# A change to a kernel

A Trainium2 kernel in raw Bass. Each change is traced through the code before it is run; then its result is given, and at the end why.

## The inputs

From the reference program:

~~~python
kernel_name = 'mk_macaron_d1_jaxref_r8_261d13'
~~~

The reference program's inputs, by name, type and shape:

~~~text
L0_attn_resid: float32 [4, 1024, 128]
L0_attn_W_Q: float32 [128, 16, 64]
L0_attn_W_K: float32 [128, 16, 64]
L0_attn_W_V: float32 [128, 16, 64]
L0_attn_W_out: float32 [64, 16, 128]
L0_attn_b_out: float32 [128]
L0_ffn_wqkv: float32 [2, 128, 1536]
L0_ffn_q_scale: float32 [2, 64]
L0_ffn_k_scale: float32 [2, 64]
L0_ffn_wo: float32 [2, 512, 128]
L0_ffn_ln_g: float32 [2, 128]
L0_ffn_ln_b: float32 [2, 128]
L0_ffn_w1: float32 [2, 128, 682]
L0_ffn_b1: float32 [2, 682]
L0_ffn_w2: float32 [2, 341, 128]
L0_ffn_b2: float32 [2, 128]
~~~

## The kernel

This version passes the check below. Parts that the changes do not touch are left out, as marked.

~~~python
from contextlib import ExitStack
import concourse.bass as bass
from concourse import mybir
F32 = mybir.dt.float32
BF16 = mybir.dt.bfloat16
ACT = mybir.ActivationFunctionType
ALU = mybir.AluOpType
AX = mybir.AxisListType
P = 128
BANK = 512
GROUP = BANK // P
LN_EPS = 1e-5
NORM_FLOOR = 1e-24
MASKED = -1e30
def build_program(nc, x_in, wq_t, wk_t, wv, w_out, b_out, wqkv, qk_scale, wo, ln_g, ln_b,
                  w1, b1, w2, b2, rot_cos, rot_sin, local_mask, not_first, causal_mask, identity,
                  out):
    B, TOKENS, DIM = x_in.shape
    T = TOKENS // P
    DEPTH, _, INNER3 = wqkv.shape
    INNER = INNER3 // 3
    DH = qk_scale.shape[3]
    HEADS = INNER // DH
    PAIRS = HEADS // 2
    HID = w2.shape[1]
    HC = (HID + P - 1) // P
    HROWS = [min(P, HID - P * j) for j in range(HC)]
    NT = DEPTH * T
    W = P // 2
    AH = wq_t.shape[1]
    ADH = wq_t.shape[0]
    APAIRS = AH // 2
    CAUSAL_SCALE = float(ADH) ** -0.5
    assert DIM == P and DH == W and ADH == W and B * P == BANK and INNER == BANK
    with ExitStack() as ctx:
        def sb(name, shape, dt=F32, at=ctx):
            return at.enter_context(nc.sbuf_tensor(name, shape, dt))
        def sem(name):
            return ctx.enter_context(nc.semaphore(name))
# ... lines 40 to 90 left out
        wq_sb = sb("wq_sb", [ADH, AH, P], at=causal)
        wk_sb = sb("wk_sb", [ADH, AH, P], at=causal)
        m_sb = sb("m_sb", [P, AH, P], at=causal)
# ... lines 94 to 108 left out
        def bank(name, n=1):
            return ctx.enter_context(nc.psum_tensor(name, [P, n * BANK], F32))
        ps_qk = bank("ps_qk", 2)
        ps_v = bank("ps_v")
        ps_t = bank("ps_t")
        ps_s = bank("ps_s", 2)
# ... lines 115 to 122 left out
        names = """bias_in ln_stats ln_aggr ln_veps ln_rstd ln_out
            a_copied a_turned h_lo h_ready qk_made v_made squared summed clamped normed_r qk_normed
            rot_sin_done rot_cos_done rotated q_turned k_turned q_ready k_kept k_ready v_kept v_ready
            s_made max_ready exp_done rinv_ready p_ready p_turned pt_ready z_made z_ready o_made
            y1_ready t1_made h2_lo h2_ready t2_made c_stats c_agg c_eps c_rstd hn_ready t3_made
            hn_t_ready w1_copied gv_made gelu_done u_done w2_made bias_added y2_done
            m_made m_ready ca_stats ca_aggr ca_veps ca_rstd ca_xn ca_turned ca_xn_t m_copied
            ca_proj ca_q_ready ca_v_ready ca_s ca_max ca_exp ca_pt ca_pt_dve ca_pt_act ca_pv
            ca_rinv_ready ca_r_made ca_rt_ready ca_z_ready ca_o ca_x_added""".split()
        S = {n: sem(n) for n in names}
        def wait(eng, s, n):
            if not isinstance(n, int) or n > 0:
                eng.wait_ge(s, n)
        def stack(eng, body):
            body(0, True, False, False, True)
            body(1, True, True, False, True)
            body(2, True, True, True, True)
            with eng.Fori(3, NT - 1) as i:
                body(i, True, True, True, True)
            body(NT - 1, True, True, True, False)
            body(NT, False, True, True, False)
            body(NT + 1, False, False, True, False)
        def pe_stack(pe, p):
            def turn_tile(i):
                step = NT * p + i
                pe.wait_ge(S["a_copied"], 16 * step + 16)
                wait(pe, S["v_ready"], step * B)
                for b in range(B):
                    mm = pe.transpose(ps_v[:, P * b:P * b + P], a_in[:, b, :], ident[:])
                mm.then_inc(S["a_turned"], 1)
            def body(i, a, b_, c, more):
                step = NT * p + i
                nA, nB, mC = step * B, (step - 1) * B, step - 2
                def scores(k):
                    pe.wait_ge(S["q_ready"], nB + k + 1)
                    pe.wait_ge(S["k_ready"], nB + k + 1)
                    wait(pe, S["exp_done"], nB + k)
                    if k == 0:
                        wait(pe, S["u_done"], (step - 2) * HC)
                    for g in range(HEADS // GROUP):
                        pe.matmul(ps_s[:, BANK * g:BANK * g + BANK], ident_bf[:],
                                  lmask[:, i - 1, :].unsqueeze(1).broadcast_to([P, GROUP, P]),
                                  start=True, stop=False, skip_group_check=True)
                    for h in range(HEADS):
                        keys = k_t[:, k, h // 2, :, :]
                        for w in range(2):
                            mm = pe.matmul(ps_s[W * w:W * w + W, P * h:P * h + P],
                                           q_t[:, k, h, W * w:W * w + W],
                                           keys[:, 0:2, :] if w else keys[:, 0:3:2, :],
                                           start=False, stop=True, skip_group_check=True)
                    mm.then_inc(S["s_made"], 1)
                def project_qk(k):
                    if k == 0:
                        pe.wait_ge(S["h_ready"], step + 1)
                        wait(pe, S["u_done"], (step - 2) * HC)
                    wait(pe, S["qk_normed"], nA + k)
                    for c_ in range(2):
                        mm = pe.matmul(ps_qk[:, INNER * c_:INNER * c_ + INNER], h_t[:, k, 0:P],
                                       wqkv_sb[:, i // T, INNER * c_:INNER * c_ + INNER],
                                       start=True, stop=True)
                    mm.then_inc(S["qk_made"], 1)
                def turn_probs(k):
                    pe.wait_ge(S["p_ready"], nB + k + 1)
                    wait(pe, S["y1_ready"], nB + k)
                    if a and k:
                        wait(pe, S["k_ready"], nA + k)
                    else:
                        wait(pe, S["k_ready"], min(nA, NT * (p + 1) * B) if isinstance(nA, int) else nA)
                    for h in range(HEADS):
                        dst = (ps_w, ps_z)[h // GROUP]
                        mm = pe.transpose(dst[:, P * (h % GROUP):P * (h % GROUP) + P],
                                          probs[:, k % 2, h, :], ident[:])
                    mm.then_inc(S["p_turned"], 1)
                def values(k):
                    pe.wait_ge(S["pt_ready"], nB + k + 1)
                    pe.wait_ge(S["v_ready"], nB + k + 1)
                    for h in range(HEADS):
                        r = W * (h % 2)
                        for w in range(2):
                            v = (v_mix, v_cur)[w]
                            mm = pe.matmul(ps_z[r:r + W, P * (h // 2) + W * w:P * (h // 2) + W * w + W],
                                           v[:, k, DH * h:DH * h + DH], probs_t[:, h, W * w:W * w + W],
                                           start=True, stop=True, skip_group_check=True)
                    mm.then_inc(S["z_made"], 1)
                def project_v(k):
                    wait(pe, S["v_ready"], nA + k)
                    pe.matmul(ps_v[:, :], h_t[:, k, 0:P], wqkv_sb[:, i // T, 2 * INNER:3 * INNER],
                              start=True, stop=True).then_inc(S["v_made"], 1)
# ... lines 211 to 224 left out
                def project_out(k):
                    pe.wait_ge(S["z_ready"], nB + k + 1)
                    for j in range(PAIRS):
                        mm = pe.matmul(ps_w[:, 0:P], z_t[:, j, :], wo_sb[:, (i - 1) // T, j, :],
                                       start=(j == 0), stop=(j == PAIRS - 1))
                    mm.then_inc(S["o_made"], 1)
                def c_turn(src, ready, need, made):
                    pe.wait_ge(S[ready], need)
                    for b in range(B):
                        mm = pe.transpose(ps_t[:, P * b:P * b + P], src[:, b, 0:P], ident[:])
                    mm.then_inc(S[made], 1)
# ... lines 236 to 251 left out
                def narrow():
                    if a:
                        pe.wait_ge(S["q_ready"], nA + B)
                    pe.wait_ge(S["u_done"], (mC + 1) * HC)
                    for b in range(B):
                        for j in range(HC):
                            mm = pe.matmul(ps_t[:, P * b:P * b + P], u_t[0:HROWS[j], j, P * b:P * b + P],
                                           w2_sb[0:HROWS[j], (i - 2) // T, j, :],
                                           start=(j == 0), stop=(j == HC - 1))
                    mm.then_inc(S["w2_made"], 1)
# ... lines 262 to 301 left out
            def shift(src, dst, lo_done, done, count, i):
                wait(act, S[done], count)
                sc.activation(dst[W:P, :, 0], dst[W:P, :, P], ACT.Copy, scale=notfirst[W:P, bass.ds(i, 1)])
                sc.copy(dst[0:W, :, 0:P], src[0:W, :].rearrange("p (b t) -> p b t", b=B))\
                  .then_inc(S[lo_done], 1)
                act.wait_ge(S[lo_done], count + 1)
                sc.copy(dst[W:P, :, 1:P + 1], src[W:P, :].rearrange("p (b t) -> p b t", b=B))\
                  .then_inc(S[done], 1)
            def shift_tile(i):
                act.wait_ge(S["a_turned"], NT * p + i + 1)
                shift(ps_v, h_t, "h_lo", "h_ready", NT * p + i, i)
# ... lines 313 to 315 left out
                def gelu(j):
                    two = (ps_s, ps_qk, ps_s)[j]
                    act.wait_ge(S["gv_made"], mC * HC + j + 1)
                    if j == 0:
                        wait(act, S["w2_made"], mC)
                    sc.activation(u_t[0:HROWS[j], j, :], two[0:HROWS[j], BANK:2 * BANK], ACT.Gelu,
                                  bias=b1_col[0:HROWS[j], bass.ds((i - 2) // T, 1), 1, j])\
                      .then_inc(S["gelu_done"], 1)
# ... lines 324 to 377 left out
                def gate(j):
                    two = (ps_s, ps_qk, ps_s)[j]
                    dve.wait_ge(S["gelu_done"], mC * HC + j + 1)
                    v.scalar_tensor_tensor(u_t[0:HROWS[j], j, :], two[0:HROWS[j], 0:BANK],
                                           b1_col[0:HROWS[j], bass.ds((i - 2) // T, 1), 0, j],
                                           u_t[0:HROWS[j], j, :], ALU.add, ALU.mult)\
                     .then_inc(S["u_done"], 1)
# ... lines 385 to 496 left out
        def pool_enter(pool, p):
            with pool.Fori(0, T) as t:
                n = T * p + t
                pool.wait_ge(S["ln_aggr"], n + 1)
                nc.gpsimd.tensor_tensor(veps[:, 0:B], mv[:, 0:B, 1], eps_t[:, 0:B], ALU.add)\
                  .then_inc(S["ln_veps"], 1)
                pool.wait_ge(S["ln_veps"], n + 1)
                nc.gpsimd.tensor_tensor(rstd[:, 0:B], veps[:, 0:B], minus_half[:, 0:B], ALU.pow)\
                  .then_inc(S["ln_rstd"], 1)
        def pool_stack(pool, p):
            g = nc.gpsimd
            def body(i, a, b_, c, more):
# ... lines 509 to 516 left out
                for k in range(B + 1):
                    if a and k:
                        pool.wait_ge(S["rot_cos_done"], nA + k)
                        g.tensor_tensor(qkr[:, :, :, :], qn[:, :, :, :], qkr[:, :, :, :], ALU.add)\
                         .then_inc(S["rotated"], 1)
                    if c and k == 1:
                        pool.wait_ge(S["c_agg"], mC + 1)
                        g.tensor_tensor(veps[:, 0:B], mv[:, 0:B, 1], eps_t[:, 0:B], ALU.add).then_inc(S["c_eps"], 1)
                        pool.wait_ge(S["c_eps"], mC + 1)
                        g.tensor_tensor(rstd[:, 0:B], veps[:, 0:B], minus_half[:, 0:B], ALU.pow)\
                         .then_inc(S["c_rstd"], 1)
                    if a and k < B:
                        pool.wait_ge(S["clamped"], nA + k + 1)
                        wait(pool, S["qk_normed"], nA + k)
                        g.tensor_tensor(rn[:, :], ss[:, :], minus_half[:, :], ALU.pow)\
                         .then_inc(S["normed_r"], 1)
                    if b_ and k < B:
                        pool.wait_ge(S["rinv_ready"], nB + k + 1)
                        g.tensor_tensor(probs[:, k % 2, :, :], probs[:, k % 2, :, :],
                                        rinv[:, k % 2, :].unsqueeze(2).broadcast_to([P, HEADS, P]),
                                        ALU.mult).then_inc(S["p_ready"], 1)
            stack(pool, body)
        HALF = T // 2
        UNITS = 2 * T
        assert HALF == GROUP and T * P == 2 * BANK
        def groups(i):
            return (i + GROUP) // GROUP
        def groups_before(i, h=0, g=0):
            return sum(2 * groups(m) for m in range(i)) + h * groups(i) + g
        EV = groups_before(T) // 2
        def causal(eng, start, pair_body, flush):
            with eng.Fori(0, B) as b:
                start(b, APAIRS * b)
                pair_body(b, 0, APAIRS * b, 0, True, False)
                with eng.Fori(0, (APAIRS - 2) // 2) as j:
                    pair_body(b, 2 * j + 1, APAIRS * b + 2 * j + 1, 1, True, True)
                    pair_body(b, 2 * j + 2, APAIRS * b + 2 * j + 2, 0, True, True)
                pair_body(b, APAIRS - 1, APAIRS * b + APAIRS - 1, 1, False, True)
                flush(b, APAIRS * b + APAIRS)
        def pe_causal(pe):
            pe.wait_ge(heads_loaded, 16 * 4)
            for h in range(AH):
                dst = (ps_qk, ps_s)[h // (2 * GROUP)]
                c0 = P * (h % (2 * GROUP))
                mm = pe.matmul(dst[:, c0:c0 + P], wq_sb[:, h, :], wk_sb[:, h, :], start=True, stop=True)
            mm.then_inc(S["m_made"], 1)
            def scores(n, par, i, h, tail):
                dst = (ps_qk, ps_s)[h]
                if i == 0:
                    pe.wait_ge(S["ca_q_ready"], 4 * n + 4)
                if i or tail:
                    pe.wait_ge(S["ca_exp"], UNITS * n + 2 * i + h - 1)
                keys = (i + 1) * P
                for c0 in range(0, keys, BANK):
                    c1 = min(keys, c0 + BANK)
                    pe.matmul(dst[:, c0:c1], qm[:, par, h, P * i:P * i + P], xn_t[:, c0:c1],
                              start=True, stop=c1 < keys, skip_group_check=True)
                pe.matmul(dst[:, P * i:P * i + P], ident_bf[:], cmask[:], start=False, stop=True,
                          skip_group_check=True).then_inc(S["ca_s"], 1)
            def turn(n, i, h):
                pe.wait_ge(S["ca_exp"], UNITS * n + 2 * i + h + 1)
                for g in range(groups(i)):
                    k = groups_before(i, h, g)
                    dst, read = ((ps_v, "ca_pt_dve"), (ps_t, "ca_pt_act"))[k % 2]
                    pe.wait_ge(S[read], EV * n + k // 2)
                    for kt in range(GROUP * g, min(i + 1, GROUP * g + GROUP)):
                        mm = pe.transpose(dst[:, P * (kt % GROUP):P * (kt % GROUP) + P],
                                          ca_p[:, i % 2, h, P * kt:P * kt + P], ident[:])
                    mm.then_inc(S["ca_pt"], 1)
            def values(n, par, i):
                k = groups_before(i + 1)
                pe.wait_ge(S["ca_pt_dve"], EV * n + (k + 1) // 2)
                pe.wait_ge(S["ca_pt_act"], EV * n + k // 2)
                if i == 0:
                    pe.wait_ge(S["ca_v_ready"], 2 * n + 2)
                if i % HALF == 0:
                    pe.wait_ge(S["ca_z_ready"], 2 * n + i // HALF)
                for kt in range(i + 1):
                    for h in range(2):
                        mm = pe.matmul(ps_z[W * h:W * h + W, P * (i % HALF):P * (i % HALF) + P],
                                       va[:, par, kt, W * h:W * h + W], ca_pt[:, i % 2, h, kt, :],
                                       start=(kt == 0), stop=(kt == i), skip_group_check=True)
                mm.then_inc(S["ca_pv"], 1)
            def spread_inverses(n, half):
                pe.wait_ge(S["ca_rinv_ready"], 2 * n + half + 1)
                for i in range(HALF * half, HALF * half + HALF):
                    mm = pe.transpose(ps_w[:, P * (i % HALF):P * (i % HALF) + P],
                                      ca_rinv[:, i % HALF, :, :], ident[:])
                mm.then_inc(S["ca_r_made"], 1)
            def project_out(n, pair, half):
                pe.wait_ge(S["ca_z_ready"], 2 * n + half + 1)
                for i in range(HALF):
                    mm = pe.matmul(ps_w[:, P * i:P * i + P], ca_z[:, P * i:P * i + P],
                                   wout_sb[:, pair, :], start=True, stop=True)
                mm.then_inc(S["ca_o"], 1)
            def project(n, pair, par, g):
                if g == 0:
                    pe.wait_ge(S["m_copied"], 16 * n + 16)
                if g < 4:
                    mm = pe.matmul(ps_w[:, :], m_cur[:, par, g // 2, :],
                                   xn_t[:, BANK * (g % 2):BANK * (g % 2) + BANK], start=True, stop=True)
                else:
                    for kt in range(GROUP * (g - 4), GROUP * (g - 3)):
                        mm = pe.matmul(ps_w[:, P * (kt % GROUP):P * (kt % GROUP) + P],
                                       xn_t[:, P * kt:P * kt + P],
                                       wv_sb[:, bass.ds(pair * P, P)], start=True, stop=True)
                mm.then_inc(S["ca_proj"], 1)
            def start(b, n):
                pe.wait_ge(S["m_ready"], 2)
                pe.wait_ge(S["ca_exp"], UNITS * n)
                pe.wait_ge(S["ca_xn"], b + 1)
                for t in range(T):
                    mm = pe.transpose(ps_qk[:, P * t:P * t + P], xn[:, t, :], ident[:])
                mm.then_inc(S["ca_turned"], 1)
                pe.wait_ge(S["ca_xn_t"], b + 1)
                for g in range(6):
                    if g == 0:
                        pe.wait_ge(S["ca_x_added"], 2 * n)
                    elif g < 5:
                        pe.wait_ge(S["ca_q_ready"], 4 * n + g)
                    else:
                        pe.wait_ge(S["ca_v_ready"], 2 * n + 1)
                    project(n, 0, 0, g)
            def pair_body(b, pair, n, par, ahead, tail):
                for i in range(T):
                    if i == 3 and ahead:
                        pe.wait_ge(S["ca_x_added"] if tail else S["ca_v_ready"], 2 * n if tail else 2 * n + 2)
                        project(n + 1, pair + 1, 1 - par, 0)
                    if i == 4 and ahead:
                        pe.wait_ge(S["ca_q_ready"], 4 * n + 5)
                        project(n + 1, pair + 1, 1 - par, 1)
                    for h in range(2):
                        scores(n, par, i, h, tail)
                        if i:
                            turn(n, i - 1, h)
                        elif tail:
                            turn(n - 1, T - 1, h)
                        if i == 7 and h == 0 and ahead:
                            pe.wait_ge(S["ca_q_ready"], 4 * n + 8)
                            project(n + 1, pair + 1, 1 - par, 4)
                    if i == 0 and tail:
                        values(n - 1, 1 - par, T - 2)
                    if i == 1 and tail:
                        values(n - 1, 1 - par, T - 1)
                        pe.wait_ge(S["ca_v_ready"], 2 * n + 2)
                        spread_inverses(n - 1, 1)
                    if i == 2 and tail:
                        project_out(n - 1, pair - 1, 1)
                    if i == 6:
                        project_out(n, pair, 0)
                    if i >= 2:
                        values(n, par, i - 2)
                    if i == 4 and ahead:
                        pe.wait_ge(S["ca_q_ready"], 4 * n + 6)
                        project(n + 1, pair + 1, 1 - par, 2)
                    if i == 5:
                        pe.wait_ge(S["ca_q_ready"] if ahead else S["ca_x_added"], 4 * n + 7 if ahead else 2 * n)
                        spread_inverses(n, 0)
                    if i == 6 and ahead:
                        pe.wait_ge(S["ca_x_added"], 2 * n + 1)
                        project(n + 1, pair + 1, 1 - par, 3)
                    if i == 7 and ahead:
                        pe.wait_ge(S["ca_v_ready"], 2 * n + 3)
                        project(n + 1, pair + 1, 1 - par, 5)
            def flush(b, n):
                for h in range(2):
                    turn(n - 1, T - 1, h)
                values(n - 1, 1, T - 2)
                values(n - 1, 1, T - 1)
                pe.wait_ge(S["ca_x_added"], 2 * n - 1)
                spread_inverses(n - 1, 1)
                project_out(n - 1, APAIRS - 1, 1)
            causal(pe, start, pair_body, flush)
        def act_causal(act):
            sc = nc.scalar
            act.wait_ge(S["m_made"], 1)
            sc.copy(m_sb[:, 0:2 * GROUP, :], ps_qk[:, :]).then_inc(S["m_ready"], 1)
            def evacuate(n, i, h):
                for g in range(groups(i)):
                    k = groups_before(i, h, g)
                    if k % 2:
                        act.wait_ge(S["ca_pt"], 2 * EV * n + k + 1)
                        k1 = min(i + 1, GROUP * g + GROUP)
                        sc.copy(ca_pt[:, i % 2, h, GROUP * g:k1, :], ps_t[:, 0:P * (k1 - GROUP * g)])\
                          .then_inc(S["ca_pt_act"], 1)
            def q_out(n, par, g):
                act.wait_ge(S["ca_proj"], 6 * n + g + 1)
                sc.activation(qm[:, par, g // 2, BANK * (g % 2):BANK * (g % 2) + BANK], ps_w[:, :],
                              ACT.Copy, scale=CAUSAL_SCALE).then_inc(S["ca_q_ready"], 1)
            def spread_out(n, half):
                act.wait_ge(S["ca_r_made"], 2 * n + half + 1)
                sc.copy(ca_rt[:, :], ps_w[:, :]).then_inc(S["ca_rt_ready"], 1)
            def start(b, n):
                act.wait_ge(S["ca_turned"], b + 1)
                sc.copy(xn_t[:, :], ps_qk[:, :]).then_inc(S["ca_xn_t"], 1)
                for g in range(4):
                    q_out(n, 0, g)
            def pair_body(b, pair, n, par, ahead, tail):
                for i in range(T):
                    for h in range(2):
                        act.wait_ge(S["ca_max"], UNITS * n + 2 * i + h + 1)
                        sc.activation(ca_p[:, i % 2, h, 0:(i + 1) * P], (ps_qk, ps_s)[h][:, 0:(i + 1) * P],
                                      ACT.Exp, bias=ca_nmax[:, par, i, h:h + 1],
                                      accum_out=ca_rsum[:, par, i, h:h + 1]).then_inc(S["ca_exp"], 1)
                        if i == 3 and h == 0 and ahead:
                            q_out(n + 1, 1 - par, 0)
                        if i == 4 and h == 0 and ahead:
                            q_out(n + 1, 1 - par, 1)
                        if i:
                            evacuate(n, i - 1, h)
                        elif tail:
                            evacuate(n - 1, T - 1, h)
                    if i == 1 and tail:
                        spread_out(n - 1, 1)
                    if i == 4 and ahead:
                        q_out(n + 1, 1 - par, 2)
                    if i == 5:
                        spread_out(n, 0)
                    if i == 6 and ahead:
                        q_out(n + 1, 1 - par, 3)
            def flush(b, n):
                for h in range(2):
                    evacuate(n - 1, T - 1, h)
                spread_out(n - 1, 1)
            causal(act, start, pair_body, flush)
        def dve_causal(dve):
            v = nc.vector
            dve.wait_ge(S["m_made"], 1)
            v.tensor_copy(m_sb[:, 2 * GROUP:AH, :], ps_s[:, :]).then_inc(S["m_ready"], 1)
            def evacuate(n, i, h):
                for g in range(groups(i)):
                    k = groups_before(i, h, g)
                    if k % 2 == 0:
                        dve.wait_ge(S["ca_pt"], 2 * EV * n + k + 1)
                        k1 = min(i + 1, GROUP * g + GROUP)
                        v.tensor_copy(ca_pt[:, i % 2, h, GROUP * g:k1, :], ps_v[:, 0:P * (k1 - GROUP * g)])\
                         .then_inc(S["ca_pt_dve"], 1)
            def v_out(n, par, g):
                dve.wait_ge(S["ca_proj"], 6 * n + g + 1)
                v.tensor_copy(va[:, par, GROUP * (g - 4):GROUP * (g - 3), :], ps_w[:, :])\
                 .then_inc(S["ca_v_ready"], 1)
            def invert(n, par, half):
                dve.wait_ge(S["ca_exp"], UNITS * n + UNITS // 2 * (half + 1))
                wait(dve, S["ca_r_made"], 2 * n + half)
                sums = ca_rsum[:, par, HALF * half:HALF * half + HALF, :]
                v.reciprocal(ca_rinv[:, :, :, :], sums.unsqueeze(3).broadcast_to([P, HALF, 2, W]))\
                 .then_inc(S["ca_rinv_ready"], 1)
            def z_out(n, half):
                dve.wait_ge(S["ca_rt_ready"], 2 * n + half + 1)
                dve.wait_ge(S["ca_pv"], T * n + HALF * (half + 1))
                v.tensor_tensor(ca_z[:, :], ps_z[:, :], ca_rt[:, :], ALU.mult).then_inc(S["ca_z_ready"], 1)
            def x_add(b, n, half):
                dve.wait_ge(S["ca_o"], 2 * n + half + 1)
                dve.wait_ge(S["ca_x_added"], 2 * n + half)
                tiles = x[:, bass.ds(b, 1), HALF * half:HALF * half + HALF, :]
                v.tensor_tensor(tiles, tiles, ps_w[:, :], ALU.add).then_inc(S["ca_x_added"], 1)
            def start(b, n):
                for t in range(T):
                    st = v.bn_stats(stats[:, t, :], x[:, bass.ds(b, 1), t, :])
                st.then_inc(S["ca_stats"], 1)
                dve.wait_ge(S["ca_stats"], b + 1)
                v.memset(spare[:, :], 0.0)
                for t in range(T):
                    st = v.bn_aggr(mv[:, t, :], stats[:, t, :])
                st.then_inc(S["ca_aggr"], 1)
                dve.wait_ge(S["ca_rstd"], b + 1)
                dve.wait_ge(S["ca_turned"], b)
                for t in range(T):
                    st = v.tensor_scalar(xn[:, t, :], x[:, bass.ds(b, 1), t, :], mv[:, t, 0:1],
                                         rstd[:, t:t + 1], ALU.subtract, ALU.mult)
                st.then_inc(S["ca_xn"], 1)
                for g in (4, 5):
                    v_out(n, 0, g)
            def pair_body(b, pair, n, par, ahead, tail):
                for i in range(T):
                    for h in range(2):
                        dve.wait_ge(S["ca_s"], UNITS * n + 2 * i + h + 1)
                        v.tensor_reduce(ca_nmax[:, par, i, h:h + 1], (ps_qk, ps_s)[h][:, 0:(i + 1) * P],
                                        AX.X, ALU.max, negate=True).then_inc(S["ca_max"], 1)
                        if i:
                            evacuate(n, i - 1, h)
                        elif tail:
                            evacuate(n - 1, T - 1, h)
                        if i == 7 and h == 0 and ahead:
                            v_out(n + 1, 1 - par, 4)
                    if i == 0 and tail:
                        invert(n - 1, 1 - par, 1)
                    if i == 1 and tail:
                        z_out(n - 1, 1)
                    if i == 2 and tail:
                        x_add(b, n - 1, 1)
                    if i == 4:
                        invert(n, par, 0)
                    if i == 5:
                        z_out(n, 0)
                    if i == 6:
                        x_add(b, n, 0)
                    if i == 7 and ahead:
                        v_out(n + 1, 1 - par, 5)
            def flush(b, n):
                for h in range(2):
                    evacuate(n - 1, T - 1, h)
                invert(n - 1, 1, 1)
                z_out(n - 1, 1)
                x_add(b, n - 1, 1)
            causal(dve, start, pair_body, flush)
        def pool_causal(pool):
            g = nc.gpsimd
            def start(b, n):
                pool.wait_ge(S["ca_aggr"], b + 1)
                g.tensor_tensor(veps[:, :], mv[:, :, 1], eps_t[:, :], ALU.add).then_inc(S["ca_veps"], 1)
                pool.wait_ge(S["ca_veps"], b + 1)
                g.tensor_tensor(rstd[:, :], veps[:, :], minus_half[:, 0:T], ALU.pow).then_inc(S["ca_rstd"], 1)
            with pool.Fori(0, B) as b:
                start(b, APAIRS * b)
        def sp_stack(sp, p):
            def body(i, a, b_, c, more):
                step = NT * p + i
                mC = step - 2
                if a:
                    if isinstance(i, int) and i == 0:
                        sp.wait_ge(S["ln_out"], T * (p + 1))
                    wait(sp, S["a_turned"], step)
                    sp.dma_start(a_in[:, :, :], y[:, :, i, :]).then_inc(S["a_copied"], 16)
                if c:
                    lay = (i - 2) // T
                    lay = lay if isinstance(lay, int) else sp.snap(lay)
                    wait(sp, S["gv_made"], mC * HC)
                    sp.dma_start(w1_cur[:, :], w1[bass.ds(lay, 1), :, :].rearrange("l k n -> k (l n)"))\
                      .then_inc(S["w1_copied"], 16)
            stack(sp, body)
        def sp_causal(sp):
            def start(b, n):
                sp.wait_ge(S["m_ready"], 2)
                sp.wait_ge(S["ca_proj"], 6 * n)
                sp.dma_start(m_cur[:, 0, :, :], m_sb[:, 0:2, :]).then_inc(S["m_copied"], 16)
            def pair_body(b, pair, n, par, ahead, tail):
                if ahead:
                    sp.wait_ge(S["ca_proj"], 6 * n + 1)
                    sp.dma_start(m_cur[:, 1 - par, :, :], m_sb[:, bass.ds(2 * pair + 2, 2), :])\
                      .then_inc(S["m_copied"], 16)
            causal(sp, start, pair_body, lambda b, n: None)
        block = ctx.enter_context(nc.Block())
        @block.sync
        def _(sp):
            sp.dma_start(x[:, :, :, :], x_in.rearrange("b (t p) d -> p b t d", p=P)).then_inc(x_loaded, 16)
            for dst, src in ((ident[:, :], identity), (wqkv_sb[:, :, :], wqkv.rearrange("l k n -> k l n")),
                             (wo_sb[:, :, :, :], wo.rearrange("l (j k) n -> k l j n", k=P)),
                             (g_col[:, :], ln_g), (b_col[:, :], ln_b), (b1_col[:, :, :, :], b1),
                             (b2_row[:, :, :], b2), (bout_row[:, :], b_out), (scale_row[:, :, :, :], qk_scale),
                             (notfirst[:, :], not_first), (probs[:, 0, 0:2, :], local_mask),
                             (probs[:, 1, 0, :], causal_mask)):
                sp.dma_start(dst, src).then_inc(const_loaded, 16)
            for j in range(HC):
                sp.dma_start(w2_sb[0:HROWS[j], :, j, :],
                             w2[:, P * j:P * j + HROWS[j], :].rearrange("l k n -> k l n")).then_inc(const_loaded, 16)
            for lay in range(DEPTH):
                for table, base in ((cos_t, rot_cos), (sin_t, rot_sin)):
                    sp.dma_start(table[:, lay * T:lay * T + T, :, :],
                                 base.rearrange("(t p) c d -> p t c d", p=P)).then_inc(const_loaded, 16)
            sp_stack(sp, 0)
            sp.wait_ge(stack_done, 1)
            for dst, src in ((wq_sb[:, :, :], wq_t), (wk_sb[:, :, :], wk_t), (wv_sb[:, :], wv),
                             (wout_sb[:, :, :], w_out)):
                sp.dma_start(dst, src).then_inc(heads_loaded, 16)
            sp_causal(sp)
            sp_stack(sp, 1)
            sp.wait_ge(stack_done, 2)
            sp.dma_start(out.rearrange("b (t p) d -> p b t d", p=P), x[:, :, :, :]).then_inc(stored, 16)
            sp.wait_ge(stored, 16)
        CONSTS = 16 * (12 + HC + 2 * DEPTH)
        @block.tensor
        def _(pe):
            pe.wait_ge(tables_ready, 1)
            pe_stack(pe, 0)
            pe_causal(pe)
            pe_stack(pe, 1)
        @block.scalar
        def _(act):
            act.wait_ge(tables_ready, 1)
            act.wait_ge(q_zeroed, 2)
            act_stack(act, 0)
            act_causal(act)
            act.wait_ge(q_zeroed, 4)
            act_stack(act, 1)
        @block.vector
        def _(dve):
            v = nc.vector
            dve.wait_ge(const_loaded, CONSTS)
            v.tensor_copy(ident_bf[:, :], ident[:, :])
            v.tensor_copy(cmask[:, :], probs[:, 1, 0, :])
            masks = lmask[:, :, :].rearrange("p (l t) k -> p l t k", l=DEPTH)
            for lay in range(DEPTH):
                v.tensor_copy(masks[:, lay, 0, :], probs[:, 0, 0, :])
                v.tensor_copy(masks[:, lay, 1:T, :],
                              probs[:, 0, 1, :].unsqueeze(1).broadcast_to([P, T - 1, P]))
                half = DH // 2
                tiles = slice(lay * T, lay * T + T)
                v.tensor_tensor(cos_t[:, tiles, :, :], cos_t[:, tiles, :, :],
                                scale_row[:, lay, :, :].unsqueeze(1).broadcast_to([P, T, 2, DH]), ALU.mult)
                for lo, hi in ((0, half), (half, 0)):
                    last = v.tensor_tensor(sin_t[:, tiles, :, lo:lo + half], sin_t[:, tiles, :, lo:lo + half],
                                           scale_row[:, lay, :, hi:hi + half].unsqueeze(1)
                                           .broadcast_to([P, T, 2, half]), ALU.mult)
            last.then_inc(tables_ready, 1)
            dve.wait_ge(tables_ready, 1)
            dve.wait_ge(x_loaded, 16)
            for p in range(2):
                dve_enter(dve, p)
                dve_stack(dve, p)
                dve.wait_ge(S["y2_done"], NT * (p + 1))
                v.scalar_tensor_tensor(x[:, :, :, :], y[:, :, NT:NT + T, :], 0.5, x[:, :, :, :],
                                       ALU.mult, ALU.add).then_inc(stack_done, 1)
                dve.wait_ge(stack_done, p + 1)
                if p == 0:
                    dve_causal(dve)
                    dve.wait_ge(S["ca_x_added"], 2 * APAIRS * B)
        @block.gpsimd
        def _(pool):
            g = nc.gpsimd
            g.memset(minus_half[:, :], -0.5)
            g.memset(eps_t[:, :], LN_EPS).then_inc(powers_ready, 1)
            pool.wait_ge(powers_ready, 1)
            pool.wait_ge(tables_ready, 1)
            for p in range(2):
                if p == 1:
                    pool.wait_ge(S["ca_x_added"], 2 * APAIRS * B)
                g.memset(q_t[0:W, :, 1:HEADS:2, :], 0.0).then_inc(q_zeroed, 1)
                pool.wait_ge(q_zeroed, 2 * p + 1)
                g.memset(q_t[W:P, :, 0:HEADS:2, :], 0.0).then_inc(q_zeroed, 1)
                pool.wait_ge(q_zeroed, 2 * p + 2)
                pool_enter(pool, p)
                pool_stack(pool, p)
                if p == 0:
                    pool.wait_ge(stack_done, 1)
                    pool_causal(pool)
def kernel(L0_attn_resid, L0_attn_W_Q, L0_attn_W_K, L0_attn_W_V, L0_attn_W_out, L0_attn_b_out,
# ... lines 954 to 977 left out
    own, before = np.where(j <= i, 0.0, MASKED), np.where(j >= i, 0.0, MASKED)
    nothing = np.full((w, w), MASKED)
# ... lines 980 to 1009 left out
    args = [nc.dram_tensor(f"in_{k}", a.shape, mb.dt.from_np(a.dtype), kind="ExternalInput").ap()
            for k, a in arrays.items()]
    result = nc.dram_tensor("result", (batches, tokens, dim), mb.dt.float32, kind="ExternalOutput").ap()
# ... lines 1013 to 1016 left out
~~~

## The check

Each version is built for the chip and then run in the instruction-level simulator with its race detector on. The run must end, and the outputs must be finite and agree with the reference within bounds. A version can fail by a data race, a semaphore race, a deadlock, NaN or inf, wrong values, a read of memory that it has not written, or a refusal by the build. The simulator fills memory that was never written with NaN and refuses most reads of bytes that still belong to an earlier tile.

## Change 1, to the kernel above

~~~diff
--- before.py
+++ after.py
@@ -126,7 +126,7 @@
             s_made max_ready exp_done rinv_ready p_ready p_turned pt_ready z_made z_ready o_made
             y1_ready t1_made h2_lo h2_ready t2_made c_stats c_agg c_eps c_rstd hn_ready t3_made
             hn_t_ready w1_copied gv_made gelu_done u_done w2_made bias_added y2_done
-            m_made m_ready ca_stats ca_aggr ca_veps ca_rstd ca_xn ca_turned ca_xn_t m_copied
+            m_made ca_stats ca_aggr ca_veps ca_rstd ca_xn ca_turned ca_xn_t m_copied
             ca_proj ca_q_ready ca_v_ready ca_s ca_max ca_exp ca_pt ca_pt_dve ca_pt_act ca_pv
             ca_rinv_ready ca_r_made ca_rt_ready ca_z_ready ca_o ca_x_added""".split()
         S = {n: sem(n) for n in names}
@@ -558,14 +558,14 @@
             for h in range(AH):
                 dst = (ps_qk, ps_s)[h // (2 * GROUP)]
                 c0 = P * (h % (2 * GROUP))
-                mm = pe.matmul(dst[:, c0:c0 + P], wq_sb[:, h, :], wk_sb[:, h, :], start=True, stop=True)
-            mm.then_inc(S["m_made"], 1)
+                pe.matmul(dst[:, c0:c0 + P], wq_sb[:, h, :], wk_sb[:, h, :], start=True, stop=True)\
+                  .then_inc(S[{0: "ca_r_made", 1: "ca_turned", 2: "ca_proj"}.get(h, "m_made")], 1)
             def scores(n, par, i, h, tail):
                 dst = (ps_qk, ps_s)[h]
                 if i == 0:
                     pe.wait_ge(S["ca_q_ready"], 4 * n + 4)
                 if i or tail:
-                    pe.wait_ge(S["ca_exp"], UNITS * n + 2 * i + h - 1)
+                    pe.wait_ge(S["ca_exp"], 1 + UNITS * n + 2 * i + h - 1)
                 keys = (i + 1) * P
                 for c0 in range(0, keys, BANK):
                     c1 = min(keys, c0 + BANK)
@@ -574,23 +574,23 @@
                 pe.matmul(dst[:, P * i:P * i + P], ident_bf[:], cmask[:], start=False, stop=True,
                           skip_group_check=True).then_inc(S["ca_s"], 1)
             def turn(n, i, h):
-                pe.wait_ge(S["ca_exp"], UNITS * n + 2 * i + h + 1)
+                pe.wait_ge(S["ca_exp"], 1 + UNITS * n + 2 * i + h + 1)
                 for g in range(groups(i)):
                     k = groups_before(i, h, g)
                     dst, read = ((ps_v, "ca_pt_dve"), (ps_t, "ca_pt_act"))[k % 2]
-                    pe.wait_ge(S[read], EV * n + k // 2)
+                    pe.wait_ge(S[read], 1 + EV * n + k // 2)
                     for kt in range(GROUP * g, min(i + 1, GROUP * g + GROUP)):
                         mm = pe.transpose(dst[:, P * (kt % GROUP):P * (kt % GROUP) + P],
                                           ca_p[:, i % 2, h, P * kt:P * kt + P], ident[:])
                     mm.then_inc(S["ca_pt"], 1)
             def values(n, par, i):
                 k = groups_before(i + 1)
-                pe.wait_ge(S["ca_pt_dve"], EV * n + (k + 1) // 2)
-                pe.wait_ge(S["ca_pt_act"], EV * n + k // 2)
+                pe.wait_ge(S["ca_pt_dve"], 1 + EV * n + (k + 1) // 2)
+                pe.wait_ge(S["ca_pt_act"], 1 + EV * n + k // 2)
                 if i == 0:
                     pe.wait_ge(S["ca_v_ready"], 2 * n + 2)
                 if i % HALF == 0:
-                    pe.wait_ge(S["ca_z_ready"], 2 * n + i // HALF)
+                    pe.wait_ge(S["ca_z_ready"], 1 + 2 * n + i // HALF)
                 for kt in range(i + 1):
                     for h in range(2):
                         mm = pe.matmul(ps_z[W * h:W * h + W, P * (i % HALF):P * (i % HALF) + P],
@@ -604,7 +604,7 @@
                                       ca_rinv[:, i % HALF, :, :], ident[:])
                 mm.then_inc(S["ca_r_made"], 1)
             def project_out(n, pair, half):
-                pe.wait_ge(S["ca_z_ready"], 2 * n + half + 1)
+                pe.wait_ge(S["ca_z_ready"], 1 + 2 * n + half + 1)
                 for i in range(HALF):
                     mm = pe.matmul(ps_w[:, P * i:P * i + P], ca_z[:, P * i:P * i + P],
                                    wout_sb[:, pair, :], start=True, stop=True)
@@ -622,8 +622,7 @@
                                        wv_sb[:, bass.ds(pair * P, P)], start=True, stop=True)
                 mm.then_inc(S["ca_proj"], 1)
             def start(b, n):
-                pe.wait_ge(S["m_ready"], 2)
-                pe.wait_ge(S["ca_exp"], UNITS * n)
+                pe.wait_ge(S["ca_exp"], 1 + UNITS * n)
                 pe.wait_ge(S["ca_xn"], b + 1)
                 for t in range(T):
                     mm = pe.transpose(ps_qk[:, P * t:P * t + P], xn[:, t, :], ident[:])
@@ -631,7 +630,7 @@
                 pe.wait_ge(S["ca_xn_t"], b + 1)
                 for g in range(6):
                     if g == 0:
-                        pe.wait_ge(S["ca_x_added"], 2 * n)
+                        pe.wait_ge(S["ca_x_added"], 1 + 2 * n)
                     elif g < 5:
                         pe.wait_ge(S["ca_q_ready"], 4 * n + g)
                     else:
@@ -640,7 +639,7 @@
             def pair_body(b, pair, n, par, ahead, tail):
                 for i in range(T):
                     if i == 3 and ahead:
-                        pe.wait_ge(S["ca_x_added"] if tail else S["ca_v_ready"], 2 * n if tail else 2 * n + 2)
+                        pe.wait_ge(S["ca_x_added"] if tail else S["ca_v_ready"], 2 * n + 1 if tail else 2 * n + 2)
                         project(n + 1, pair + 1, 1 - par, 0)
                     if i == 4 and ahead:
                         pe.wait_ge(S["ca_q_ready"], 4 * n + 5)
@@ -670,10 +669,10 @@
                         pe.wait_ge(S["ca_q_ready"], 4 * n + 6)
                         project(n + 1, pair + 1, 1 - par, 2)
                     if i == 5:
-                        pe.wait_ge(S["ca_q_ready"] if ahead else S["ca_x_added"], 4 * n + 7 if ahead else 2 * n)
+                        pe.wait_ge(S["ca_q_ready"] if ahead else S["ca_x_added"], 4 * n + 7 if ahead else 2 * n + 1)
                         spread_inverses(n, 0)
                     if i == 6 and ahead:
-                        pe.wait_ge(S["ca_x_added"], 2 * n + 1)
+                        pe.wait_ge(S["ca_x_added"], 1 + 2 * n + 1)
                         project(n + 1, pair + 1, 1 - par, 3)
                     if i == 7 and ahead:
                         pe.wait_ge(S["ca_v_ready"], 2 * n + 3)
@@ -683,14 +682,15 @@
                     turn(n - 1, T - 1, h)
                 values(n - 1, 1, T - 2)
                 values(n - 1, 1, T - 1)
-                pe.wait_ge(S["ca_x_added"], 2 * n - 1)
+                pe.wait_ge(S["ca_x_added"], 1 + 2 * n - 1)
                 spread_inverses(n - 1, 1)
                 project_out(n - 1, APAIRS - 1, 1)
             causal(pe, start, pair_body, flush)
         def act_causal(act):
             sc = nc.scalar
-            act.wait_ge(S["m_made"], 1)
-            sc.copy(m_sb[:, 0:2 * GROUP, :], ps_qk[:, :]).then_inc(S["m_ready"], 1)
+            act.wait_ge(S["m_made"], AH - 3)
+            for h, done in ((0, "ca_pt_act"), (GROUP, "ca_exp")):
+                sc.copy(m_sb[:, h:h + GROUP, :], ps_qk[:, P * h:P * h + BANK]).then_inc(S[done], 1)
             def evacuate(n, i, h):
                 for g in range(groups(i)):
                     k = groups_before(i, h, g)
@@ -700,14 +700,14 @@
                         sc.copy(ca_pt[:, i % 2, h, GROUP * g:k1, :], ps_t[:, 0:P * (k1 - GROUP * g)])\
                           .then_inc(S["ca_pt_act"], 1)
             def q_out(n, par, g):
-                act.wait_ge(S["ca_proj"], 6 * n + g + 1)
+                act.wait_ge(S["ca_proj"], 1 + 6 * n + g + 1)
                 sc.activation(qm[:, par, g // 2, BANK * (g % 2):BANK * (g % 2) + BANK], ps_w[:, :],
                               ACT.Copy, scale=CAUSAL_SCALE).then_inc(S["ca_q_ready"], 1)
             def spread_out(n, half):
-                act.wait_ge(S["ca_r_made"], 2 * n + half + 1)
+                act.wait_ge(S["ca_r_made"], 1 + 2 * n + half + 1)
                 sc.copy(ca_rt[:, :], ps_w[:, :]).then_inc(S["ca_rt_ready"], 1)
             def start(b, n):
-                act.wait_ge(S["ca_turned"], b + 1)
+                act.wait_ge(S["ca_turned"], 1 + b + 1)
                 sc.copy(xn_t[:, :], ps_qk[:, :]).then_inc(S["ca_xn_t"], 1)
                 for g in range(4):
                     q_out(n, 0, g)
@@ -741,8 +741,11 @@
             causal(act, start, pair_body, flush)
         def dve_causal(dve):
             v = nc.vector
-            dve.wait_ge(S["m_made"], 1)
-            v.tensor_copy(m_sb[:, 2 * GROUP:AH, :], ps_s[:, :]).then_inc(S["m_ready"], 1)
+            dve.wait_ge(S["m_made"], AH - 3)
+            for h, done in ((0, "ca_x_added"), (3, "ca_pt_dve"), (6, "ca_z_ready")):
+                h1 = min(h + 3, 2 * GROUP)
+                v.tensor_copy(m_sb[:, 2 * GROUP + h:2 * GROUP + h1, :], ps_s[:, P * h:P * h1])\
+                 .then_inc(S[done], 1)
             def evacuate(n, i, h):
                 for g in range(groups(i)):
                     k = groups_before(i, h, g)
@@ -752,12 +755,12 @@
                         v.tensor_copy(ca_pt[:, i % 2, h, GROUP * g:k1, :], ps_v[:, 0:P * (k1 - GROUP * g)])\
                          .then_inc(S["ca_pt_dve"], 1)
             def v_out(n, par, g):
-                dve.wait_ge(S["ca_proj"], 6 * n + g + 1)
+                dve.wait_ge(S["ca_proj"], 1 + 6 * n + g + 1)
                 v.tensor_copy(va[:, par, GROUP * (g - 4):GROUP * (g - 3), :], ps_w[:, :])\
                  .then_inc(S["ca_v_ready"], 1)
             def invert(n, par, half):
-                dve.wait_ge(S["ca_exp"], UNITS * n + UNITS // 2 * (half + 1))
-                wait(dve, S["ca_r_made"], 2 * n + half)
+                dve.wait_ge(S["ca_exp"], 1 + UNITS * n + UNITS // 2 * (half + 1))
+                wait(dve, S["ca_r_made"], 1 + 2 * n + half)
                 sums = ca_rsum[:, par, HALF * half:HALF * half + HALF, :]
                 v.reciprocal(ca_rinv[:, :, :, :], sums.unsqueeze(3).broadcast_to([P, HALF, 2, W]))\
                  .then_inc(S["ca_rinv_ready"], 1)
@@ -767,7 +770,7 @@
                 v.tensor_tensor(ca_z[:, :], ps_z[:, :], ca_rt[:, :], ALU.mult).then_inc(S["ca_z_ready"], 1)
             def x_add(b, n, half):
                 dve.wait_ge(S["ca_o"], 2 * n + half + 1)
-                dve.wait_ge(S["ca_x_added"], 2 * n + half)
+                dve.wait_ge(S["ca_x_added"], 1 + 2 * n + half)
                 tiles = x[:, bass.ds(b, 1), HALF * half:HALF * half + HALF, :]
                 v.tensor_tensor(tiles, tiles, ps_w[:, :], ALU.add).then_inc(S["ca_x_added"], 1)
             def start(b, n):
@@ -780,7 +783,7 @@
                     st = v.bn_aggr(mv[:, t, :], stats[:, t, :])
                 st.then_inc(S["ca_aggr"], 1)
                 dve.wait_ge(S["ca_rstd"], b + 1)
-                dve.wait_ge(S["ca_turned"], b)
+                dve.wait_ge(S["ca_turned"], 1 + b)
                 for t in range(T):
                     st = v.tensor_scalar(xn[:, t, :], x[:, bass.ds(b, 1), t, :], mv[:, t, 0:1],
                                          rstd[:, t:t + 1], ALU.subtract, ALU.mult)
@@ -847,12 +850,13 @@
             stack(sp, body)
         def sp_causal(sp):
             def start(b, n):
-                sp.wait_ge(S["m_ready"], 2)
-                sp.wait_ge(S["ca_proj"], 6 * n)
+                sp.wait_ge(S["ca_exp"], 1 + UNITS * n)
+                sp.wait_ge(S["ca_z_ready"], 1 + 2 * n)
+                sp.wait_ge(S["ca_proj"], 1 + 6 * n)
                 sp.dma_start(m_cur[:, 0, :, :], m_sb[:, 0:2, :]).then_inc(S["m_copied"], 16)
             def pair_body(b, pair, n, par, ahead, tail):
                 if ahead:
-                    sp.wait_ge(S["ca_proj"], 6 * n + 1)
+                    sp.wait_ge(S["ca_proj"], 1 + 6 * n + 1)
                     sp.dma_start(m_cur[:, 1 - par, :, :], m_sb[:, bass.ds(2 * pair + 2, 2), :])\
                       .then_inc(S["m_copied"], 16)
             causal(sp, start, pair_body, lambda b, n: None)
@@ -930,7 +934,7 @@
                 dve.wait_ge(stack_done, p + 1)
                 if p == 0:
                     dve_causal(dve)
-                    dve.wait_ge(S["ca_x_added"], 2 * APAIRS * B)
+                    dve.wait_ge(S["ca_x_added"], 1 + 2 * APAIRS * B)
         @block.gpsimd
         def _(pool):
             g = nc.gpsimd
@@ -940,7 +944,7 @@
             pool.wait_ge(tables_ready, 1)
             for p in range(2):
                 if p == 1:
-                    pool.wait_ge(S["ca_x_added"], 2 * APAIRS * B)
+                    pool.wait_ge(S["ca_x_added"], 1 + 2 * APAIRS * B)
                 g.memset(q_t[0:W, :, 1:HEADS:2, :], 0.0).then_inc(q_zeroed, 1)
                 pool.wait_ge(q_zeroed, 2 * p + 1)
                 g.memset(q_t[W:P, :, 0:HEADS:2, :], 0.0).then_inc(q_zeroed, 1)
~~~

### Trace

1. The diff, hunk by hunk.
 - The name `m_ready` leaves the semaphore list.
 - `pe_causal` head loop: each matmul into `ps_qk`/`ps_s` now increments: h=0 `ca_r_made`, h=1 `ca_turned`, h=2 `ca_proj`, the rest `m_made`.
 - `scores`, `turn`, `values`, `project_out`: thresholds on `ca_exp`, `ca_pt_dve`/`ca_pt_act` and `ca_z_ready` rise by 1.
 - PE `start`: the `m_ready` wait goes; `ca_exp` and `ca_x_added` waits rise by 1.
 - PE `pair_body` and `flush`: `ca_x_added` waits rise by 1.
 - `act_causal`: waits `m_made` at `AH - 3`; two copies of `ps_qk` into `m_sb`, incrementing `ca_pt_act`, then `ca_exp`; `q_out`, `spread_out`, `start` waits rise.
 - `dve_causal`: three copies of `ps_s` into `m_sb`, incrementing `ca_x_added`, `ca_pt_dve`, `ca_z_ready`; `v_out`, `invert`, `x_add`, `start` waits rise.
 - `sp_causal`: `m_ready` becomes `ca_exp` and `ca_z_ready`; `ca_proj` waits rise.
 - The final DVE and Pool waits on `ca_x_added` rise.

2. Sizes. `ps_qk` and `ps_s` are two banks each, 1024 columns. `dst = (ps_qk, ps_s)[h // (2 * GROUP)]` with GROUP=4 puts heads 0..7 in the first, 8..15 in the second, and the `m_sb` slices imply AH=16. B=4, T=8, APAIRS=8, UNITS=16; `groups` gives 1,1,1,1,2,2,2,2, so EV=24/2=12.

3. Does `m_made >= AH - 3` show all sixteen products landed? Heads 3..15 make 13 increments, and 16-3=13, so only h=15's increment can reach the value. Heads 0, 1, 2 signal elsewhere, yet they were issued earlier on the same engine. The Trainium skill, on TensorE, states that matmuls start and complete in program order, and that an increment attached to the matmul fires on completion. So the copies read finished PSUM, and no PE write overlaps them in those banks.

4. Do the copies cover `m_sb` exactly? ACT: h=0 writes heads 0..3 from columns 0..511; h=4 writes heads 4..7 from 512..1023. DVE: h=0 gives `h1`=3, heads 8..10, columns 0..383; h=3 gives 6, heads 11..13, columns 384..767; h=6 gives min(9,8)=8, heads 14..15, columns 768..1023. All sixteen heads are written once with equal element counts. ACT holds `ps_qk` and DVE holds `ps_s`, so they share no bank. Both may read PSUM and write SBUF.

5. Who now guards `m_sb` against the SP load? At b=0, n=0, SP waits `ca_exp >= 1`, `ca_z_ready >= 1`, `ca_proj >= 1`. The first `ca_exp` increment is ACT's second copy; the first `ca_z_ready` increment is DVE's third copy. Could the earlier copies, with their own signals on `ca_pt_act`, `ca_x_added` and `ca_pt_dve`, still be unfinished? ScalarE and VectorE queues are strict FIFO per the Trainium skill, and the kernel already rests on the last instruction's increment covering a run: eight `tensor_scalar` writes of `xn` signal only with `st.then_inc(S["ca_xn"], 1)`, and PE reads all eight. The load is therefore ordered after all five copies. Later `pair_body` loads of heads 2*pair+2 follow on the same SP stream.

6. The removed PE wait guarded two overwrites. For `ps_qk`: `start` transposes into it after `ca_exp >= 1 + UNITS * n`, which is 1 at n=0, hence after ACT's second copy. For `ps_s`, first overwritten in `scores(..., h=1)`: no direct wait on DVE's third copy remains. Is it ordered? `pe.wait_ge(S["ca_xn"], b + 1)` precedes it, and DVE issues that `ca_xn` increment after its three copies in one in-order stream, with `ca_stats` and other waits between. DVE has finished reading `ps_s` by then.

7. Can an unshifted wait meet the extra increment too early? Each semaphore with an offset of 1:
 - `ca_exp`: `scores`, `turn`, PE `start`, `invert`, SP `start`; all have +1. Example `turn(0,0,0)`: needs 2, the copy plus the first Exp. Middle, n=9, i=4, h=1: 1+144+9+1=155, the copy plus 154 Exps. Good.
 - `ca_pt_dve` and `ca_pt_act`: both `turn` and `values`, +1. At n=0, k=0 the wait is 1, met by DVE's second copy; `values(0,0,0)` has k=2, giving 2 and 2, one copy plus one evacuation each.
 - `ca_z_ready`: `values`, `project_out` and SP `start`, +1; for n=0, half=0 `project_out` needs 2.
 - `ca_r_made`: `spread_out` needs 2 at n=0; `invert` needs 1, met by matmul h=0, where formerly no wait was made.
 - `ca_turned`: ACT needs 2 at b=0, DVE needs 1; at b=3 they need 5 and 4, with 1+4 increments in all.
 - `ca_proj`: `q_out` needs 2 at n=0, g=0; `v_out` needs 6 at g=4; SP needs 1+6n and 2+6n.
 - `ca_x_added`: `start`, i==3 tail, i==5 not ahead, i==6, `flush`, `x_add`, DVE end and Pool end all shifted. Total is 1+64=65, equal to the last waits.
 `ca_q_ready`, `ca_v_ready`, `ca_o`, `ca_pv`, `ca_rinv_ready`, `ca_rt_ready` gained no increment and no shift. Left-out stack bodies cannot be checked for these names.

8. Can one value be reached by different increments in different orders? PE alone raises `m_made`, `ca_r_made`, `ca_turned`, `ca_proj`; ACT alone `ca_exp`, `ca_pt_act`; DVE alone `ca_x_added`, `ca_pt_dve`, `ca_z_ready`. Single in-order producers and no clears fix which increment meets each wait.

9. Do the new SP waits close a cycle at b=1, n=8? SP needs `ca_exp` 129, `ca_z_ready` 17, `ca_proj` 49. All 16 `z_out` and 128 Exps belong to b=0, finished through `flush`; none needs SP's next copy. PE's `project(8,...)` needs `m_copied` 144, but the line before it already requires `ca_x_added` 17, which comes after z 17. At b=3, n=24, the needs are 385, 49 and 145, all from earlier batches. No cycle.

10. Builder matters. `mm` disappears from the outer loop, but each nested function assigns its own before use. Every instruction carries at most one increment, and no printed line still names `S["m_ready"]`.

11. Weighing: no fault survives in the printed lines. The riskiest new access is the SP load of `m_sb` with several copies signalling elsewhere; it closes on `sp.wait_ge(S["ca_z_ready"], 1 + 2 * n)` with the `ca_exp` wait. PE's reuse of `ps_s` closes on the `ca_xn` wait. The forecast is a pass.

Verdict before the run: it passes the check (chance of passing: 93 in 100).

### Result

The version passed the check.

## Why change 1 passed

A near version failed with a data race:

~~~text
PsumBankConflict: PSUM bank conflict (core 0): PE WRITE(ps_qk) and the earlier Activation READ(ps_qk) both use PSUM bank 1, partitions 0-31, and nothing orders them: the earlier instruction is Activation instruction #1122 and engine PE is only synchronized with Activation instructions through #1121.
Prior Instruction I-6146 : ACT TensorCopy out=[dt.float32@m_sb_set+512:[[2048, 128], [1, 512]]] in=[dt.float32@ps_qk_set+512:[[1024, 128], [1, 512]]]  update:S[ca_pt_act]++1
[cut]
~~~

From that version to this one:

~~~diff
--- before.py
+++ after.py
@@ -690,5 +690,5 @@
             sc = nc.scalar
             act.wait_ge(S["m_made"], AH - 3)
-            for h, done in ((0, "ca_exp"), (GROUP, "ca_pt_act")):
+            for h, done in ((0, "ca_pt_act"), (GROUP, "ca_exp")):
                 sc.copy(m_sb[:, h:h + GROUP, :], ps_qk[:, P * h:P * h + BANK]).then_inc(S[done], 1)
             def evacuate(n, i, h):
@@ -851,5 +851,5 @@
         def sp_causal(sp):
             def start(b, n):
-                sp.wait_ge(S["ca_pt_act"], 1 + EV * n)
+                sp.wait_ge(S["ca_exp"], 1 + UNITS * n)
                 sp.wait_ge(S["ca_z_ready"], 1 + 2 * n)
                 sp.wait_ge(S["ca_proj"], 1 + 6 * n)
~~~

The riskiest place is ACT's pair of copies out of `ps_qk`, which now signal two different semaphores. PE's `start` transposes eight tiles over both banks of `ps_qk` and has one wait that names ACT's copies: `pe.wait_ge(S["ca_exp"], 1 + UNITS * n)`, which is 1 at n=0. The wait orders PE behind both copies only if the later copy raises `ca_exp`. Here it does: `((0, "ca_pt_act"), (GROUP, "ca_exp"))`.

In the near version the tuple was reversed. The first copy raised `ca_exp`, so PE was synchronized only through ACT #1121, while #1122, the copy that reads bank 1 and updates `ca_pt_act`, was still unordered against PE's write of `ps_qk`. The message names that read, its `ca_pt_act` update and bank 1.

The rule, from the message and the code: a wait met by a compute instruction's increment covers the engine's compute instructions up to that one, not later ones. SP's wait moved to `ca_exp` with the swap, so the `m_sb` load still follows ACT's last copy. On DVE the last copy raises `ca_z_ready`, which SP awaits, and PE's reuse of `ps_s` follows `ca_xn`, issued after all three copies. Before the change, `m_ready` at 2 covered both engines.

On a chip. No chip run of this version is shown, and a pass in the simulator leaves that open.

The trace in hindsight. Step 6 decided it: `ca_exp` at 1 is met by ACT's second copy, so both banks of `ps_qk` have been read before PE overwrites them. Step 5 makes the same point for SP and `m_sb`.

One slip, in step 7: for `invert` it says "where formerly no wait was made". `wait` skips only a plain integer that is not above zero; n derives from `APAIRS * b`, a loop value, so `wait_ge` was emitted, with a threshold of 0 at n=0. The value 1 is right.

The other recounted numbers hold: 13 increments of `m_made`, EV 12, `ca_x_added` 65, `ca_proj` 49 and 145, `m_copied` 144.

The passing run settles, for the simulator, the doubt in step 7 about these names in left-out bodies.

To carry over. When one completion semaphore is replaced by several, check that each wait names the semaphore raised by the last of the producer's instructions it must cover, or by a later compute instruction of the same engine, since an earlier one's increment leaves the later ones unordered.
